# Splitting the block-diagonal key placement of the attention stage between DMA and the scalar engine

A Trainium2 kernel in raw Bass, reviewed for correctness before it was run.

## The reference

~~~python
import numpy as np
import jax
import jax.numpy as jnp
def _softmax(x, axis=-1):
    return jax.nn.softmax(x, axis=axis)
def _gelu(x):
    return jax.nn.gelu(x, approximate=True)
def _silu(x):
    return jax.nn.silu(x)
def _sigmoid(x):
    return jax.nn.sigmoid(x)
def _layernorm(x, axis=-1, eps=1e-05):
    m = jnp.mean(x, axis=axis, keepdims=True)
    v = jnp.var(x, axis=axis, keepdims=True)
    return (x - m) / jnp.sqrt(v + eps)
def _scatter_add(tgt, idx, src, axis=0):
    return tgt.at[idx].add(src)
def _segment_sum(src, seg, n):
    return jax.ops.segment_sum(src, seg, n)
kernel_name = 'mk_perceiver_d1_seqx_r4_e1e522'
def setup_inputs(seed: int=0):
    np.random.seed(seed)
    _w = jnp.asarray
    def _rec_inputs():
        import jax
        import jax.numpy as jnp
        _rk = jax.random.key(seed)
        x = -0.0003929 + 0.9999 * jax.random.normal(jax.random.fold_in(_rk, 1), (64, 64, 256), jnp.float32)
        _lenS = 64 - jax.random.randint(jax.random.fold_in(_rk, 7), (64,), 0, max(1, 64 // 4) + 1, jnp.int32)
        _lenS2 = 256 - jax.random.randint(jax.random.fold_in(_rk, 8), (64,), 0, max(1, 256 // 4) + 1, jnp.int32)
        _ctx_768P = jax.random.normal(jax.random.fold_in(_rk, 11), (64, 16, 192), jnp.float32)
        _ctx_768c = jax.random.dirichlet(jax.random.fold_in(_rk, 511), 0.3 * jnp.ones((16,), jnp.float32), (64, 256))
        _ctx_768t = jnp.einsum('bsk,bkd->bsd', _ctx_768c, _ctx_768P)
        _ctx_768t = _ctx_768t * jax.lax.rsqrt(jnp.mean(jnp.square(_ctx_768t)) + 1e-12) * 0.953939
        ctx_768 = -7.36909e-05 + 0.999899 * (_ctx_768t + 0.3 * jax.random.normal(jax.random.fold_in(_rk, 611), (64, 256, 192), jnp.float32))
        return (x, ctx_768)
    x, ctx_768 = _rec_inputs()
    def _L0_xattn_setup():
        import jax, jax.numpy as jnp
        import numpy as np
        EPS = 1e-08
        key = jax.random.key(seed)
        kv, kt, k1, k2, k3, k4 = jax.random.split(key, 6)
        B, S = (16, 256)
        VD, TD, H = (256, 192, 128)
        visual_features = jax.random.normal(kv, (B, S, VD), dtype=jnp.float32)
        text_features = jax.random.normal(kt, (B, S, TD), dtype=jnp.float32)
        Wv = jax.random.normal(k1, (H, VD), dtype=jnp.float32) * (1.0 / np.sqrt(VD))
        bv = jax.random.normal(k2, (H,), dtype=jnp.float32) * 0.01
        Wt = jax.random.normal(k3, (H, TD), dtype=jnp.float32) * (1.0 / np.sqrt(TD))
        bt = jax.random.normal(k4, (H,), dtype=jnp.float32) * 0.01
        return {'visual_features': visual_features, 'text_features': text_features, 'Wv': Wv, 'bv': bv, 'Wt': Wt, 'bt': bt}
    _L0_xattn_all = _L0_xattn_setup()
    _L0_xattn_in = {k: v for k, v in _L0_xattn_all.items() if k in ('Wv', 'bv', 'Wt', 'bt')}
    del _L0_xattn_all
    def _L0_attn_setup():
        import jax, jax.numpy as jnp
        import numpy as np
        D_MODEL = 256
        NUM_HEADS = 16
        HEAD_DIM = D_MODEL // NUM_HEADS
        B, S = (2, 512)
        EPS = 1e-08
        key = jax.random.key(seed)
        ks = jax.random.split(key, 9)
        sc = 1.0 / np.sqrt(D_MODEL)
        return {'x': jax.random.normal(ks[0], (B, S, D_MODEL), jnp.float32), 'wq': jax.random.normal(ks[1], (D_MODEL, D_MODEL), jnp.float32) * sc, 'bq': jax.random.normal(ks[2], (D_MODEL,), jnp.float32) * 0.01, 'wk': jax.random.normal(ks[3], (D_MODEL, D_MODEL), jnp.float32) * sc, 'bk': jax.random.normal(ks[4], (D_MODEL,), jnp.float32) * 0.01, 'wv': jax.random.normal(ks[5], (D_MODEL, D_MODEL), jnp.float32) * sc, 'bv': jax.random.normal(ks[6], (D_MODEL,), jnp.float32) * 0.01, 'wo': jax.random.normal(ks[7], (D_MODEL, D_MODEL), jnp.float32) * sc, 'bo': jax.random.normal(ks[8], (D_MODEL,), jnp.float32) * 0.01}
    _L0_attn_all = _L0_attn_setup()
    _L0_attn_in = {k: v for k, v in _L0_attn_all.items() if k in ('wq', 'bq', 'wk', 'bk', 'wv', 'bv', 'wo', 'bo')}
    del _L0_attn_all
    def _L0_ffn_setup():
        import jax, jax.numpy as jnp
        import numpy as np
        B, S, D, E, F = (2, 512, 256, 14, 512)
        key = jax.random.key(seed)
        k = jax.random.split(key, 4)
        h = jax.random.normal(k[0], (B, S, D), dtype=jnp.float32)
        router_w = jax.random.normal(k[1], (D, E), dtype=jnp.float32) * 0.02
        w1 = jax.random.uniform(k[2], (E, D, F), dtype=jnp.float32, minval=-1.0, maxval=1.0) * float(np.sqrt(6.0 / D))
        w2 = jax.random.uniform(k[3], (E, F, D), dtype=jnp.float32, minval=-1.0, maxval=1.0) * float(np.sqrt(6.0 / F))
        b1 = jnp.zeros((E, F), dtype=jnp.float32)
        b2 = jnp.zeros((E, D), dtype=jnp.float32)
        return {'h': h, 'router_w': router_w, 'w1': w1, 'b1': b1, 'w2': w2, 'b2': b2}
    _L0_ffn_all = _L0_ffn_setup()
    _L0_ffn_in = {k: v for k, v in _L0_ffn_all.items() if k in ('router_w', 'w1', 'b1', 'w2', 'b2')}
    del _L0_ffn_all
    return {'x': x, 'ctx_768': ctx_768, 'L0_xattn_Wv': _L0_xattn_in['Wv'], 'L0_xattn_bv': _L0_xattn_in['bv'], 'L0_xattn_Wt': _L0_xattn_in['Wt'], 'L0_xattn_bt': _L0_xattn_in['bt'], 'L0_attn_wq': _L0_attn_in['wq'], 'L0_attn_bq': _L0_attn_in['bq'], 'L0_attn_wk': _L0_attn_in['wk'], 'L0_attn_bk': _L0_attn_in['bk'], 'L0_attn_wv': _L0_attn_in['wv'], 'L0_attn_bv': _L0_attn_in['bv'], 'L0_attn_wo': _L0_attn_in['wo'], 'L0_attn_bo': _L0_attn_in['bo'], 'L0_ffn_router_w': _L0_ffn_in['router_w'], 'L0_ffn_w1': _L0_ffn_in['w1'], 'L0_ffn_b1': _L0_ffn_in['b1'], 'L0_ffn_w2': _L0_ffn_in['w2'], 'L0_ffn_b2': _L0_ffn_in['b2']}
def reference(x, ctx_768, L0_xattn_Wv, L0_xattn_bv, L0_xattn_Wt, L0_xattn_bt, L0_attn_wq, L0_attn_bq, L0_attn_wk, L0_attn_bk, L0_attn_wv, L0_attn_bv, L0_attn_wo, L0_attn_bo, L0_ffn_router_w, L0_ffn_w1, L0_ffn_b1, L0_ffn_w2, L0_ffn_b2):
    import jax
    import jax.numpy as jnp
    def _L0_xattn_ref(visual_features, text_features, Wv, bv, Wt, bt):
        import jax, jax.numpy as jnp
        import numpy as np
        EPS = 1e-08
        v = jnp.einsum('bsd,hd->bsh', visual_features, Wv) + bv
        t = jnp.einsum('bsd,hd->bsh', text_features, Wt) + bt
        dots = jnp.einsum('bih,bjh->bij', v, t)
        vn = jnp.linalg.norm(v, axis=-1)
        tn = jnp.linalg.norm(t, axis=-1)
        denom = jnp.maximum(vn[:, :, None] * tn[:, None, :], EPS)
        return dots / denom
    def _L0_attn_ref(x, wq, bq, wk, bk, wv, bv, wo, bo):
        import jax, jax.numpy as jnp
        import numpy as np
        D_MODEL = 256
        NUM_HEADS = 16
        HEAD_DIM = D_MODEL // NUM_HEADS
        B, S = (2, 512)
        EPS = 1e-08
        b, s, d = x.shape
        h, hd = (NUM_HEADS, HEAD_DIM)
        def proj(w, bias):
            return (jnp.einsum('bsd,ed->bse', x, w) + bias).reshape(b, s, h, hd).transpose(0, 2, 1, 3)
        q = proj(wq, bq)
        k = proj(wk, bk)
        v = proj(wv, bv)
        scores = jnp.einsum('bhqd,bhkd->bhqk', q, k) / np.sqrt(hd)
        attn = jax.nn.softmax(scores, axis=-1)
        o = jnp.einsum('bhqk,bhkd->bhqd', attn, v)
        v_norm_sq = jnp.sum(v * v, axis=-1, keepdims=True)
        align = jnp.sum(o * v, axis=-1, keepdims=True) / (v_norm_sq + EPS)
        o = o - align * v
        o = o.transpose(0, 2, 1, 3).reshape(b, s, d)
        return jnp.einsum('bsd,ed->bse', o, wo) + bo
    def _L0_ffn_ref(h, router_w, w1, b1, w2, b2):
        import jax, jax.numpy as jnp
        import numpy as np
        B, S, D, E, F = (2, 512, 256, 14, 512)
        Bb, Ss, Dd = h.shape
        x = h.reshape(-1, Dd)
        logits = x @ router_w
        assignments = jnp.argmax(logits, axis=-1)
        probs = jax.nn.softmax(logits, axis=-1)
        weights = jnp.take_along_axis(probs, assignments[:, None], axis=1)[:, 0]
        hid = jnp.einsum('nd,edf->nef', x, w1) + b1
        hid = jax.nn.gelu(hid, approximate=False)
        all_out = jnp.einsum('nef,efd->ned', hid, w2) + b2
        sel = jnp.take_along_axis(all_out, assignments[:, None, None], axis=1)[:, 0, :]
        moe_out = (sel * weights[:, None]).reshape(Bb, Ss, Dd)
        return moe_out
    x = x + _L0_xattn_ref(_layernorm(x, axis=-1), ctx_768, L0_xattn_Wv, L0_xattn_bv, L0_xattn_Wt, L0_xattn_bt)
    x = x + _L0_attn_ref(_layernorm(x, axis=-1), L0_attn_wq, L0_attn_bq, L0_attn_wk, L0_attn_bk, L0_attn_wv, L0_attn_bv, L0_attn_wo, L0_attn_bo)
    x = x + _L0_ffn_ref(_layernorm(x, axis=-1), L0_ffn_router_w, L0_ffn_w1, L0_ffn_b1, L0_ffn_w2, L0_ffn_b2)
    return x
_drawn_inputs = setup_inputs
def setup_inputs(seed=0):
    import zlib
    import numpy as np
    out = dict(_drawn_inputs(seed))
    spreads = {'L0_ffn_b1': (0.0, 0.68), 'L0_ffn_b2': (0.0, 0.676)}
    factors = {'L0_xattn_bv': 21.271,
     'L0_xattn_bt': 46.176,
     'L0_attn_bq': 8.0,
     'L0_attn_bk': 64.0,
     'L0_attn_bv': 3.406,
     'L0_attn_bo': 2.911}
    for name, (base, spread) in spreads.items():
        noise = np.random.default_rng([zlib.crc32(name.encode()), seed]).standard_normal(out[name].shape)
        drawn = base * np.exp(spread * noise) if base else spread * noise
        out[name] = jnp.asarray(drawn.astype(out[name].dtype))
    for name, factor in factors.items():
        out[name] = (out[name] * factor).astype(out[name].dtype)
    return out
~~~

## The kernel before

This version passed the check below.

Parts that the change does not touch are left out, as marked.

~~~python
from contextlib import ExitStack
import numpy as np
import concourse.bass as bass
from concourse import mybir
F32 = mybir.dt.float32
BF16 = mybir.dt.bfloat16
U32 = mybir.dt.uint32
I32 = mybir.dt.int32
ALU = mybir.AluOpType
ACT = mybir.ActivationFunctionType
AX = mybir.AxisListType
P = 128
B, S, D = 64, 64, 256
SC, DC, H = 256, 192, 128
NH, HD = 16, 16
E, F = 14, 512
NTOK = B * S
NT = NTOK // P
CK = DC // 2
KC = D // P
FC = F // P
HC = P // HD
NPAIR = NH // 2
VW = 2 * (HD + 1)
EW = KC * F + FC * D
NSLOT = NTOK // P + E - 1
EVEN = -(-(NTOK // P + E // 2) // 4) * 4
REGION = NTOK + P
PAD0 = 8
REC = 264
R_RSTD, R_MEAN, R_VAR, R_PROB, R_TOK = D, D + 1, D + 2, D + 3, D + 4
NOWHERE = 1 << 20
LN_EPS, ATT_EPS, COS_EPS = 1e-5, 1e-8, 1e-8
ZEROED, CONSTS = 8, 11
LO, HI = 8, 28
TURN = 4
def need(engine, semaphore, value, most=None):
# ... lines 38 to 42 left out
    engine.wait_ge(semaphore, value)
def run_steps(engine, step, first, last, lo=LO, hi=HI, turn=TURN):
    for i in range(first, lo):
        step(i, i % turn)
    with engine.Fori(0, (hi - lo) // turn) as n:
        for k in range(turn):
            step(n * turn + (lo + k), (lo + k) % turn)
    for i in range(hi, last):
        step(i, i % turn)
def live(t):
    return not isinstance(t, int) or 0 <= t < NT
def run_slots(engine, step, first, last, used_tab):
    run_steps(engine, lambda i, k: step(i, k, (0, EVEN)), first, EVEN + last, LO, EVEN - 4)
    used = engine.value_load(used_tab[0:1, 0:1], min_val=0, max_val=NSLOT)
    with engine.If(used > EVEN):
        for i in range(EVEN + first, NSLOT + last):
            step(i, i % 4, (EVEN, NSLOT))
def within(t, part):
    return not isinstance(t, int) or part[0] <= t < part[1]
def arrivals(t, slot, ring, each):
    if isinstance(t, int):
        return each * (t // ring + 1)
    return (t - slot) * (each // ring) + each
def build(nc, x, ctxT, wvT, wtT, xbv, xbt, wqT, wkT, avT, woT, bq, bk, bv, bo, routerT, weights, b1T, b2, out):
    routed = nc.dram_tensor("routed", ((E + 1) * REGION, REC), F32).ap()
    ctx = ExitStack()
    with ctx:
        def sb(name, shape, dtype=F32):
            return ctx.enter_context(nc.sbuf_tensor(name, shape, dtype))
        def sem(name):
            return ctx.enter_context(nc.semaphore(name))
        W = sb("W", [P, E * EW])
# ... lines 75 to 112 left out
        arena = sb("arena", [P, 10560])
        kd = arena[:, 0:4096].rearrange("p (s c b j) -> p s c b j", s=2, c=KC, b=2)
        prob = arena[:, 4096:6144].rearrange("p (s j) -> p s j", s=2)
        probT = arena[:, 6144:8192].rearrange("p (s j) -> p s j", s=2)
# ... lines 117 to 131 left out
        qT = sb("qT", [P, 2, KC * P])
        kT = sb("kT", [P, 2, KC * P])
        v_s = sb("v_s", [P, 4, D])
        v_swap = sb("v_swap", [P, 2, D])
# ... lines 136 to 148 left out
        vareps3 = sb("vareps3", [P, 1])
        x3n = sb("x3n", [P, 2, D])
        x3T = sb("x3T", [P, 2, D])
        rec = sb("rec", [P, 4, REC])
        logit = sb("logit", [P, 2, E])
        top8 = sb("top8", [P, 8])
        arg8 = sb("arg8", [P, 8], U32)
        argf = sb("argf", [P, 2, 1])
        ntop = sb("ntop", [P, 2, 1])
        onehot = sb("onehot", [P, 2, E], BF16)
        earlier = sb("earlier", [P, 2, E], BF16)
        expl = sb("expl", [P, E])
        lsum = sb("lsum", [P, 2, 1])
        ranked = sb("ranked", [P, E])
        rank = sb("rank", [P, 1])
        posf = sb("posf", [P, 1])
        pos = sb("pos", [P, 4, 1], U32)
        counts = sb("counts", [NSLOT, E])
        plan_i = sb("plan_i", [NSLOT, E], I32)
        ends = sb("ends", [NSLOT, 2, PAD0 + E])
        origin = sb("origin", [NSLOT, E + 1])
        rise = sb("rise", [NSLOT, E])
        passed = sb("passed", [NSLOT, E])
        risen = sb("risen", [NSLOT, E])
        slot_e = sb("slot_e", [NSLOT, 1])
        slot_b = sb("slot_b", [NSLOT, 1])
        expert_tab = sb("expert_tab", [1, NSLOT], I32)
        base_tab = sb("base_tab", [1, NSLOT], I32)
        used_tab = sb("used_tab", [1, 1], I32)
        psum = ctx.enter_context(nc.psum_tensor("psum", [P, 8 * 512], F32))
        def bank(n, width=512):
            return psum[:, n * 512:n * 512 + width]
        x_in = [sem(f"x_in{n}") for n in range(4)]
        ctx_in = [sem(f"ctx_in{n}") for n in range(4)]
        kd_in = [sem(f"kd_in{n}") for n in range(2)]
        swap_in = [sem(f"swap_in{n}") for n in range(2)]
        rec_out = [sem(f"rec_out{n}") for n in range(4)]
        rec_in = [sem(f"rec_in{n}") for n in range(4)]
        y_out = [sem(f"y_out{n}") for n in range(4)]
        names = """
            first_made
            a_consts_in consts_in zeroed consts_made vd_ones weights_in b2_in pads_out
            a_stats_raw a_stats a_vareps a_rstd a_xn a_xT_psum a_xT t_psum t_sbuf v_psum v_sbuf
            vnorm_psum vnorm_sbuf norms_psum dots_psum norms_sbuf norms_inv cos_sbuf tok_sum
            stats_raw stats_ok vareps_ok rstd_ok xn_ok xT_psum xT_ok qk_psum k_ok q_ok
            val_psum val_ok vv_ok vvsum_raw rvv_raw rvv_ok vd_ok s_psum smax_ok centred exp_ok pT_psum pT_ok
            o_psum rsum_ok on_ok ov_ok dot_ok coef_ok along_ok of_ok oT_psum oT_ok wo_psum x3_ok
            bo_added stats3_raw stats3_ok vareps3_ok rstd3_ok x3n_ok x3T_psum x3T_ok l_psum logit_ok
            top_ok arg_ok argf_ok ntop_ok onehot_ok earlier_ok lsum_ok token_ok rank_psum ranked_ok rank_ok
            posf_ok pos_ok count_psum plan columns_ok rows_psum plan_ok
            g_token g_xg g_xT_psum g_xT g_h_psum g_h g_hT_psum g_hT g_y_psum g_ysum g_y
        """.split()
        s = {n: sem(n) for n in names}
        block = ctx.enter_context(nc.Block())
        @block.sync
        def _(sp):
            rest = [(wq_s[:, :, :], wqT), (wk_s[:, :, :], wkT), (av_s[:, :, :], avT), (wo_s[:, :, :], woT),
                    (rt_s[:, :, :], routerT), (bq_s[:, :], bq), (bk_s[:, :], bk), (b1_s[:, :], b1T),
                    (bv_s[:, :], bv.broadcast_to([P, D])), (bo_s[:, :], bo.broadcast_to([P, D]))]
            def load_tokens(i, k):
                if isinstance(i, int) and i == 4:
                    for to, source in rest:
                        sp.dma_start(to, source).then_inc(s["consts_in"], 16)
                need(sp, x_in[k], arrivals(i - 4, k, 4, 16))
                sp.dma_start(rows(i), x[bass.ds(i * P, P), :]).then_inc(x_in[k], 16)
                need(sp, s["t_psum"], i - 3)
                sp.dma_start(ctx_in_sb[0:CK, k], ctxT[bass.ds(i, 1)].rearrange("o p c j -> (o p) c j"))\
                    .then_inc(ctx_in[k], 16)
            run_steps(sp, load_tokens, 0, NT)
            sp.wait_ge(s["consts_made"], CONSTS)
            sp.dma_start(routed.rearrange("(e r) c -> r e c", r=REGION)[0:P],
                         pad_rec[:, :].unsqueeze(1).broadcast_to([P, E + 1, REC])).then_inc(s["pads_out"], 16)
            sp.wait_ge(s["zeroed"], ZEROED)
            sp.wait_ge(s["cos_sbuf"], NT)
            def load_expert(e):
                sp.dma_start(W[:, e * EW:(e + 1) * EW].rearrange("p (h j) -> p h j", h=2),
                             weights[2 * e:2 * e + 2].rearrange("h p j -> p h j")).then_inc(s["weights_in"], 16)
            def attention_moves(i, k):
                p = k % 2
                if live(i):
                    need(sp, s["s_psum"], i - 1)
                if not isinstance(i, int):
                    half = i - LO
                    sp.dma_start(W[:, bass.ds(half * (EW // 2), EW // 2)],
                                 weights[bass.ds(half, 1)].rearrange("o p j -> (o p) j")).then_inc(s["weights_in"], 16)
                elif i == HI:
                    sp.wait_ge(s["x3_ok"], 16)
                    load_expert(E - 4)
                    load_expert(E - 3)
                elif i == HI + 2:
                    sp.wait_ge(s["x3_ok"], 24)
                    load_expert(E - 2)
                if live(i):
                    need(sp, s["k_ok"], i + 1)
                    for h in range(HC):
                        r = slice(h * HD, (h + 1) * HD)
                        sp.dma_start(kd[r, p, :, :, h * S:(h + 1) * S].rearrange("p c b j -> p (c b) j"),
                                     kT[r, p, :].rearrange("p (n j) -> p n j", j=S)).then_inc(kd_in[p], 16)
                    need(sp, s["val_ok"], i + 1)
                    need(sp, s["vd_ok"], i - 1)
                    for b in range(2):
                        sp.dma_start(v_swap[(1 - b) * S:(2 - b) * S, p, :], v_s[b * S:(b + 1) * S, k, :])\
                            .then_inc(swap_in[p], 16)
            run_steps(sp, attention_moves, 0, NT)
            sp.wait_ge(s["x3_ok"], NT)
            load_expert(E - 1)
            sp.dma_start(b2_s, b2.broadcast_to([P, E * D])).then_inc(s["b2_in"], 16)
            sp.wait_ge(s["plan_ok"], 3)
            sp.wait_ge(s["pads_out"], 16)
            for r in range(4):
                sp.wait_ge(rec_out[r], arrivals(NT - 4 + r, r, 4, 16))
            def load_slot(i, k, part):
                need(sp, s["g_y"], i - 3)
                need(sp, s["g_token"], i - 3)
                at = sp.value_load(base_tab[0:1, bass.ds(i, 1)], min_val=0, max_val=E * REGION)
                sp.dma_start(slot_rec[:, k, :], routed[bass.ds(at, P), :]).then_inc(rec_in[k], 16)
                if isinstance(i, int) and i == part[1] - 1:
                    for t in range(i - 3, i + 1):
                        sp.wait_ge(y_out[t % 4], arrivals(t, t % 4, 4, 16))
            run_slots(sp, load_slot, 0, 0, used_tab)
        @block.gpsimd
        def _(pool):
            for tile, value in ((ident, 0.0), (mhalf, -0.5), (eps, LN_EPS), (ones, 1.0)):
                pool.memset(tile[:], value).then_inc(s["first_made"], 1)
            pool.wait_ge(s["first_made"], 4)
            pool.affine_select(out=ident[:, :], in_=ident[:, :], compare_op=ALU.not_equal, fill=1.0, base=0,
                               pattern=[[-1, P]], channel_multiplier=1).then_inc(s["first_made"], 1)
            def later_consts(i):
                if i < 4:
                    pool.memset(arena[:, i * 1024:(i + 1) * 1024], 0.0).then_inc(s["zeroed"], 1)
                elif i < 6:
                    half = 2 * NPAIR * VW
                    pool.memset(arena[:, 8192 + (i - 4) * half:8192 + (i - 3) * half], 0.0).then_inc(s["zeroed"], 1)
                    pool.memset((rec, pad_rec)[i - 4][:], 0.0).then_inc(s["zeroed"], 1)
                elif i == 6:
                    for tile, value in ((before16, 1.0), (zero_u, 0), (ones16, 1.0), (earlier, 1.0)):
                        pool.memset(tile[:], value).then_inc(s["consts_made"], 1)
                    pool.wait_ge(s["consts_made"], 4)
                    pool.affine_select(out=before16[:, :], in_=before16[:, :], compare_op=ALU.is_gt, fill=0.0, base=0,
                                       pattern=[[1, P]], channel_multiplier=-1).then_inc(s["consts_made"], 1)
# ... lines 289 to 311 left out
            def attention_step(i, k):
# ... lines 313 to 333 left out
                if live(y):
                    need(pool, s["coef_ok"], y + 1)
                    v_y = v_s[:, (k - 3) % 4, :].rearrange("p (h d) -> p h d", h=NH)
                    pool.tensor_tensor(along[:, :].rearrange("p (h d) -> p h d", h=NH), v_y,
                                       coef[:, :].unsqueeze(2).broadcast_to([P, NH, HD]), ALU.mult)\
                        .then_inc(s["along_ok"], 1)
                if live(x):
# ... lines 341 to 343 left out
                if live(i):
                    need(pool, s["val_ok"], i + 1)
                    need(pool, s["vvsum_raw"], i)
                    pool.tensor_tensor(vv[:, :], v_s[:, k % 4, :], v_s[:, k % 4, :], ALU.mult).then_inc(s["vv_ok"], 1)
                if live(n):
                    p = k % 2
# ... lines 350 to 365 left out
            def expert_step(i, k, part):
# ... lines 367 to 370 left out
                if within(t, part):
                    need(pool, rec_in[r], arrivals(t, r, 4, 16))
                    if not isinstance(t, int) or t >= 4:
                        need(pool, y_out[r], arrivals(t - 4, r, 4, 16))
                    pool.tensor_tensor(token_of[:, r, :], slot_rec[:, r, R_TOK:R_TOK + 1].bitcast(U32), zero_u[:, :],
                                       ALU.add).then_inc(s["g_token"], 1)
# ... lines 377 to 383 left out
        def _(dve):
            dve.wait_ge(s["first_made"], 5)
            def ones_of_values():
                dve.wait_ge(s["zeroed"], ZEROED)
                for q in range(2):
                    for b in range(2):
                        dve.memset(vd[0:S, q, b, :, HD:HD + 1], 1.0).then_inc(s["vd_ones"], 1)
                        dve.memset(vd[S:P, q, b, :, VW - 1:VW], 1.0).then_inc(s["vd_ones"], 1)
                dve.memset(ends[:, :, :], 0.0).then_inc(s["vd_ones"], 1)
            def context_step(i, k):
                t, n, u = i + 1, i + 2, i - 2
                p, q = (k + 1) % 2, k % 2
                if live(n):
                    need(dve, x_in[(k + 2) % 4], arrivals(n, (k + 2) % 4, 4, 16))
                    need(dve, s["a_vareps"], n - 1)
                    dve.bn_stats(stats[:, q, :], rows(n)).then_inc(s["a_stats_raw"], 1)
# ... lines 400 to 417 left out
            def attention_step(i, k):
                t, n, u, y, w, z = i + 1, i + 2, i - 1, i - 3, i - 4, i - 5
                r, zp, zr = (k - 4) % 4, (k - 5) % 2, (k - 5) % 4
                o_ps = bank(7, NH * (HD + 1)).rearrange("p (h d) -> p h d", h=NH)
                if live(w):
                    need(dve, s["wo_psum"], w + 1)
                    need(dve, s["bo_added"], w + 1)
                    if not isinstance(w, int) or w >= 4:
                        need(dve, rec_out[r], arrivals(w - 4, r, 4, 16))
                    dve.tensor_tensor(rec[:, r, 0:D], bank(6, D), rows(w), ALU.add).then_inc(s["x3_ok"], 1)
                if live(y):
                    need(dve, s["o_psum"], y + 1)
                    dve.reciprocal(rsum[:, :], o_ps[:, :, HD]).then_inc(s["rsum_ok"], 1)
                if live(w):
                    need(dve, s["x3_ok"], w + 1)
# ... lines 433 to 444 left out
                if live(y):
                    need(dve, s["rsum_ok"], y + 1)
                    dve.tensor_tensor(o_n[:, :].rearrange("p (h d) -> p h d", h=NH), o_ps[:, :, 0:HD],
                                      rsum[:, :].unsqueeze(2).broadcast_to([P, NH, HD]), ALU.mult)\
                        .then_inc(s["on_ok"], 1)
                if live(z):
# ... lines 451 to 468 left out
                if live(i):
                    need(dve, s["val_psum"], i + 1)
                    need(dve, s["along_ok"], i - 3)
                    dve.tensor_tensor(v_s[:, k % 4, :], bank(6, D), bv_s[:, :], ALU.add).then_inc(s["val_ok"], 1)
                if live(y):
                    need(dve, s["ov_ok"], y + 1)
                    dve.tensor_reduce(dot[:, :], ov[:, :].rearrange("p (h d) -> p h d", h=NH), AX.X, ALU.add)\
                        .then_inc(s["dot_ok"], 1)
                    need(dve, s["dot_ok"], y + 1)
                    need(dve, s["rvv_ok"], y + 1)
                    dve.tensor_tensor(coef[:, :], dot[:, :], rvv[:, (k - 3) % 4, :], ALU.mult).then_inc(s["coef_ok"], 1)
                if live(u):
                    need(dve, s["vv_ok"], u + 1)
                    dve.tensor_reduce(vvsum[:, :], vv[:, :].rearrange("p (h d) -> p h d", h=NH), AX.X, ALU.add)\
                        .then_inc(s["vvsum_raw"], 1)
                if live(n):
                    q = k % 2
# ... lines 486 to 516 left out
                if live(u):
                    need(dve, s["vvsum_raw"], u + 1)
                    dve.tensor_scalar(vvsum[:, :], vvsum[:, :], ATT_EPS, None, ALU.add).then_inc(s["rvv_raw"], 1)
                s_ps = psum[:, 0:NH * S].rearrange("p (h j) -> p h j", h=NH)
                if live(u):
                    need(dve, s["s_psum"], u + 1)
                    dve.tensor_reduce(smax[:, :], s_ps, AX.X, ALU.max).then_inc(s["smax_ok"], 1)
                if live(z):
                    need(dve, s["lsum_ok"], z + 1)
# ... lines 526 to 528 left out
                if live(u):
                    need(dve, s["rvv_raw"], u + 1)
                    dve.reciprocal(rvv[:, (k - 1) % 4, :], vvsum[:, :]).then_inc(s["rvv_ok"], 1)
                if live(w):
                    need(dve, s["logit_ok"], w + 1)
                if live(u):
                    need(dve, s["smax_ok"], u + 1)
                    need(dve, s["pT_psum"], u - 1)
                    dve.tensor_tensor(prob[:, (k - 1) % 2, :].rearrange("p (h j) -> p h j", h=NH), s_ps,
                                      smax[:, :].unsqueeze(2).broadcast_to([P, NH, S]), ALU.subtract)\
                        .then_inc(s["centred"], 1)
            run_steps(dve, context_step, -2, NT - 1)
            dve.wait_ge(s["a_vareps"], NT - 1)
# ... lines 542 to 599 left out
            def expert_step(i, k, part):
                t, u = i + 1, i - 1
                if within(t, part):
                    r = (k + 1) % 4
                    need(dve, rec_in[r], arrivals(t, r, 4, 16))
                    need(dve, s["g_xT_psum"], t - 1)
                    dve.tensor_scalar(xg[:, r % 2, :], slot_rec[:, r, 0:D], slot_rec[:, r, R_MEAN:R_MEAN + 1],
# ... lines 607 to 611 left out
                if within(u, part):
# ... lines 613 to 619 left out
                    if not isinstance(u, int) or u >= 4:
                        need(dve, y_out[r], arrivals(u - 4, r, 4, 16))
                    dve.scalar_tensor_tensor(yout[:, r, :], ysum[:, p, :], slot_rec[:, r, R_PROB:R_PROB + 1],
                                             slot_rec[:, r, 0:D], ALU.mult, ALU.add).then_inc(s["g_y"], 1)
            run_slots(dve, expert_step, -1, 1, used_tab)
        @block.scalar
        def _(act):
            for to, source in ((wt_s[:, :, :], wtT), (wv_s[:, :, :], wvT), (xbv_s[:, :], xbv), (xbt_s[:, :], xbt)):
                act.dma_start(to, source).then_inc(s["a_consts_in"], 16)
            act.preload_act_table(ACT.Sqrt)
            act.wait_ge(s["a_consts_in"], 64)
            def context_step(i, k):
                t, p, n, u, q = i, k % 2, i + 1, i - 1, (k - 1) % 2
                if live(t):
                    need(act, s["v_psum"], t + 1)
                    need(act, s["dots_psum"], t - 1)
                    act.activation(vsq[:, p, :], bank(1, P), ACT.Square, bias=xbv_s[:, 0:1])
                    act.activation(vT[:, p, :], bank(1, P), ACT.Identity, bias=xbv_s[:, 0:1]).then_inc(s["v_sbuf"], 1)
                if live(n):
                    need(act, s["a_xT_psum"], n + 1)
                    need(act, s["v_psum"], n - 1)
                    act.activation(xnT[:, q, :], bank(0, D), ACT.Copy).then_inc(s["a_xT"], 1)
                if live(t):
                    need(act, s["t_psum"], t + 1)
                    act.activation(tT[:, p, :], bank(2 + p), ACT.Identity, bias=xbt_s[:, 0:1])
                    act.activation(tsq[:, p, :], bank(2 + p), ACT.Square, bias=xbt_s[:, 0:1]).then_inc(s["t_sbuf"], 1)
                if live(u):
                    need(act, s["norms_psum"], u + 1)
                    need(act, s["norms_inv"], u - 1)
                    act.activation(norm[:, q, :], bank(4 + q, SC), ACT.Sqrt).then_inc(s["norms_sbuf"], 1)
                if live(t):
                    need(act, s["vnorm_psum"], t + 1)
                    act.activation(vnorm[:, p, :], bank(0)[:, 2 * P:3 * P], ACT.Copy).then_inc(s["vnorm_sbuf"], 1)
            run_steps(act, context_step, -1, NT + 1)
            def attention_step(i, k):
                p, t, u, v, y, w, z = k % 2, i + 1, i - 1, i - 2, i - 3, i - 4, i - 5
                if live(z):
                    zp = (k - 5) % 2
                    need(act, s["ntop_ok"], z + 1)
                    need(act, s["pos_ok"], z - 1)
                    act.activation(expl[:, :], logit[:, zp, :], ACT.Exp, bias=ntop[:, zp, :], accum_out=lsum[:, zp, :])\
                        .then_inc(s["lsum_ok"], 1)
                if live(i):
                    need(act, s["qk_psum"], i + 1)
                    if not isinstance(i, int) or i >= 2:
                        need(act, kd_in[p], arrivals(i - 2, p, 2, 128))
                    for c in range(KC):
                        last = act.activation(kT[:, p, c * P:(c + 1) * P], bank(4)[:, c * P:(c + 1) * P],
                                              ACT.Identity, bias=bk_s[:, c:c + 1])
                    last.then_inc(s["k_ok"], 1)
                if live(w):
                    need(act, s["x3T_psum"], w + 1)
                    need(act, s["l_psum"], w - 1)
                    act.activation(x3T[:, p, :], bank(5, D), ACT.Copy).then_inc(s["x3T_ok"], 1)
                if live(v):
                    need(act, s["pT_psum"], v + 1)
                    need(act, s["o_psum"], v - 1)
                    act.activation(probT[:, p, :], psum[:, 1024:2048], ACT.Copy).then_inc(s["pT_ok"], 1)
                if live(i):
                    need(act, s["s_psum"], i - 1)
                    for c in range(KC):
                        last = act.activation(qT[:, p, c * P:(c + 1) * P], bank(4)[:, (KC + c) * P:(KC + c + 1) * P],
                                              ACT.Identity, bias=bq_s[:, c:c + 1])
                    last.then_inc(s["q_ok"], 1)
                if live(u):
                    q, r = (k - 1) % 2, (k - 1) % 4
                    need(act, swap_in[q], arrivals(u, q, 2, 32))
                    need(act, s["o_psum"], u - 1)
                    def heads(tile, odd):
                        return tile.rearrange("p (n o d) -> p n o d", n=NPAIR, o=2)[:, :, odd]
                    act.activation(vd[0:S, q, 0, :, 0:HD], heads(v_s[0:S, r, :], 0), ACT.Copy)
                    act.activation(vd[S:P, q, 0, :, HD + 1:VW - 1], heads(v_swap[S:P, q, :], 1), ACT.Copy)
                    act.activation(vd[0:S, q, 1, :, 0:HD], heads(v_swap[0:S, q, :], 0), ACT.Copy)
                    act.activation(vd[S:P, q, 1, :, HD + 1:VW - 1], heads(v_s[S:P, r, :], 1), ACT.Copy)\
                        .then_inc(s["vd_ok"], 1)
                if live(y):
                    q = (k - 3) % 2
                    need(act, s["oT_psum"], y + 1)
                    need(act, s["wo_psum"], y - 1)
                    act.activation(oT[:, q, :], bank(5, D), ACT.Copy).then_inc(s["oT_ok"], 1)
                if live(t):
                    need(act, s["xT_psum"], t + 1)
                    need(act, s["val_psum"], t - 1)
                    act.activation(xnT[:, 1 - p, :], bank(5, D), ACT.Copy).then_inc(s["xT_ok"], 1)
                if live(u):
                    q = (k - 1) % 2
                    need(act, s["centred"], u + 1)
                    act.activation(prob[:, q, :], prob[:, q, :], ACT.Exp, scale=HD ** -0.5).then_inc(s["exp_ok"], 1)
            attention_step(-1, 3)
            act.preload_act_table(ACT.Exp)
            act.wait_ge(s["consts_in"], 16 * 10)
            act.wait_ge(s["vd_ones"], 9)
            run_steps(act, attention_step, 0, NT + 5)
            act.preload_act_table(ACT.Gelu)
            act.wait_ge(s["plan_ok"], 3)
            def expert_step(i, k, part):
                t = i + 1
                if within(t, part):
                    q = (k + 1) % 2
                    need(act, s["g_xT_psum"], t + 1)
                    need(act, s["g_h_psum"], t - 1)
                    act.activation(xgT[:, q, :], bank(6 + q, D), ACT.Copy).then_inc(s["g_xT"], 1)
                if within(i, part):
                    p = k % 2
                    e = act.value_load(expert_tab[0:1, bass.ds(i, 1)], min_val=0, max_val=E - 1)
                    need(act, s["g_hT_psum"], i + 1)
                    need(act, s["g_y_psum"], i - 1)
                    for f in range(FC):
                        last = act.activation(hidT[:, p, f * P:(f + 1) * P], bank(4 + p)[:, f * P:(f + 1) * P], ACT.Gelu,
                                              bias=b1_s[:, bass.ds(e * FC + f, 1)])
                    last.then_inc(s["g_hT"], 1)
            run_slots(act, expert_step, -1, 0, used_tab)
        @block.tensor
        def _(pe):
            pe.wait_ge(s["a_consts_in"], 64)
            pe.wait_ge(s["first_made"], 5)
            def turn(tile, source, signal):
                for c in range(KC):
                    mm = pe.transpose(tile[:, c * P:(c + 1) * P], source[:, c * P:(c + 1) * P], ident[:, :])
                mm.then_inc(signal, 1)
            def context_step(i, k):
                t, p, n, u, q = i, k % 2, i + 1, i - 1, (k - 1) % 2
                if live(t):
# ... lines 743 to 747 left out
                    mm.then_inc(s["v_psum"], 1)
                    need(pe, ctx_in[k], arrivals(t, k, 4, 16))
                    need(pe, s["t_sbuf"], t - 1)
                    for c in range(2):
                        mm = pe.matmul(bank(2 + p), wt_s[:, c, :], ctx_in_sb[0:CK, k, c, :], start=c == 0, stop=c == 1)
                    mm.then_inc(s["t_psum"], 1)
                if live(n):
                    need(pe, s["a_xn"], n + 1)
                    need(pe, s["vnorm_sbuf"], n - 1)
                    turn(bank(0), xn[:, q, :], s["a_xT_psum"])
                if live(u):
                    need(pe, s["t_sbuf"], u + 1)
                    need(pe, s["vnorm_sbuf"], u + 1)
                    need(pe, s["norms_sbuf"], u - 1)
                    for b in range(2):
                        h = slice(b * S, (b + 1) * S)
                        mm = pe.matmul(bank(4 + q, SC)[h, :], vnorm[:, q, h], tsq[:, q, b * SC:(b + 1) * SC],
                                       start=True, stop=True)
                    mm.then_inc(s["norms_psum"], 1)
                    need(pe, s["cos_sbuf"], u - 1)
                    for b in range(2):
                        h = slice(b * S, (b + 1) * S)
                        mm = pe.matmul(bank(6 + q, SC)[h, :], vT[:, q, h], tT[:, q, b * SC:(b + 1) * SC],
                                       start=True, stop=True)
                    mm.then_inc(s["dots_psum"], 1)
                if live(t):
                    need(pe, s["a_xT"], n + 1, NT)
                    need(pe, s["v_sbuf"], t + 1)
                    pe.matmul(bank(0)[:, 2 * P:3 * P], ones[:, :], vsq[:, p, :], start=True, stop=True)\
                        .then_inc(s["vnorm_psum"], 1)
            run_steps(pe, context_step, -1, NT + 1)
            pe.wait_ge(s["consts_in"], 16 * 10)
            pe.wait_ge(s["consts_made"], CONSTS)
            pe.wait_ge(s["norms_sbuf"], NT)
            def attention_step(i, k):
                p, t, u, v, y, w, z = k % 2, i + 1, i - 1, i - 2, i - 3, i - 4, i - 5
                def scores(c):
                    q = (k - 1) % 2
                    for b in range(2):
                        h = slice(b * S, (b + 1) * S)
                        mm = pe.matmul(bank(c)[h, :], qT[:, q, c * P + b * S:c * P + (b + 1) * S], kd[:, q, c, b, :],
                                       start=True, stop=True)
                    return mm
                def first_scores():
                    if live(u):
                        q = (k - 1) % 2
                        need(pe, kd_in[q], arrivals(u, q, 2, 128))
                        need(pe, s["q_ok"], u + 1)
                        need(pe, s["centred"], u)
                        scores(0)
                def second_scores():
                    if live(u):
                        scores(1).then_inc(s["s_psum"], 1)
                early = isinstance(i, int) and i == NT
                if early:
                    first_scores()
                    second_scores()
                if live(i):
                    need(pe, s["xT_ok"], i + 1)
                    need(pe, s["q_ok"], i)
                    for m, weight in enumerate((wk_s, wq_s)):
                        for c in range(KC):
                            at = (m * KC + c) * P
                            for d in range(KC):
                                mm = pe.matmul(bank(4)[:, at:at + P], weight[:, d, c * P:(c + 1) * P],
                                               xnT[:, p, d * P:(d + 1) * P], start=d == 0, stop=d == KC - 1)
                    mm.then_inc(s["qk_psum"], 1)
                if live(v):
                    need(pe, s["exp_ok"], v + 1)
                    need(pe, s["pT_ok"], v)
                    for n in range(NPAIR):
                        mm = pe.transpose(psum[:, 1024 + n * P:1024 + (n + 1) * P], prob[:, p, n * P:(n + 1) * P],
                                          ident[:, :])
                    mm.then_inc(s["pT_psum"], 1)
                if live(i):
                    need(pe, s["val_ok"], i)
                    need(pe, s["x3_ok"], i - 3)
                    for d in range(KC):
                        mm = pe.matmul(bank(6, D), xnT[:, p, d * P:(d + 1) * P], av_s[:, d, :], start=d == 0,
                                       stop=d == KC - 1)
                    mm.then_inc(s["val_psum"], 1)
                if live(w):
                    need(pe, s["x3n_ok"], w + 1)
                    need(pe, s["oT_ok"], w + 1)
                    need(pe, s["xT_ok"], i + 1, NT)
                    turn(bank(5), x3n[:, p, :], s["x3T_psum"])
                if not early:
                    first_scores()
                if live(z):
                    zp = (k - 5) % 2
                    need(pe, s["val_ok"], i + 1, NT)
                    need(pe, s["earlier_ok"], z)
                    need(pe, s["onehot_ok"], z + 1)
                    pe.matmul(bank(6)[:, 320:320 + E], before16[:, :], onehot[:, zp, :], start=True, stop=False)
                    pe.matmul(bank(6)[:, 320:320 + E], ones16[:, :], earlier[:, zp, :], start=False, stop=True)\
                        .then_inc(s["rank_psum"], 1)
                if live(w):
                    need(pe, s["x3T_ok"], w + 1)
                    need(pe, s["val_ok"], i + 1, NT)
                    for d in range(KC):
                        mm = pe.matmul(bank(6)[:, 352:352 + E], x3T[:, p, d * P:(d + 1) * P], rt_s[:, d, :],
# ... lines 849 to 857 left out
                if live(v):
                    need(pe, s["pT_ok"], v + 1)
                    need(pe, s["vd_ok"], v + 1)
                    need(pe, s["on_ok"], v)
                    for n in range(NPAIR):
                        for b in range(2):
                            h = slice(b * S, (b + 1) * S)
                            mm = pe.matmul(bank(7)[h, n * VW:(n + 1) * VW], probT[:, p, n * P + b * S:n * P + (b + 1) * S],
                                           vd[:, p, b, n, :], start=True, stop=True)
# ... lines 867 to 872 left out
                if live(y):
                    need(pe, s["x3_ok"], y)
                    need(pe, s["val_ok"], i + 1, NT)
                    need(pe, s["oT_ok"], y + 1)
                    need(pe, s["logit_ok"], w + 1, NT)
# ... lines 878 to 957 left out
def kernel(**inputs):
# ... lines 959 to 962 left out
    args = {n: nc.dram_tensor(n, a.shape, F32, kind="ExternalInput").ap() for n, a in arrays.items()}
    args["out"] = nc.dram_tensor("out", (NTOK, D), F32, kind="ExternalOutput").ap()
# ... lines 965 to 968 left out
~~~

## The change

Each attention step scatters the keys of 16 heads into the block-diagonal tile `kd` so that one matmul scores eight heads at once. Eight small SBUF-to-SBUF DMAs per step did all of it. The four blocks that start at partitions 0, 32, 64 and 96 are now copied by the scalar engine, and only the four odd blocks stay on DMA. A new semaphore `kd_ok` tells the tensor engine that the copied half is in place, and the `kd_in` counts drop from 128 to 64 per step.

~~~diff
--- before.py
+++ after.py
@@ -190,9 +190,9 @@
             a_consts_in consts_in zeroed consts_made vd_ones weights_in b2_in pads_out
             a_stats_raw a_stats a_vareps a_rstd a_xn a_xT_psum a_xT t_psum t_sbuf v_psum v_sbuf
             vnorm_psum vnorm_sbuf norms_psum dots_psum norms_sbuf norms_inv cos_sbuf tok_sum
             stats_raw stats_ok vareps_ok rstd_ok xn_ok xT_psum xT_ok qk_psum k_ok q_ok
-            val_psum val_ok vv_ok vvsum_raw rvv_raw rvv_ok vd_ok s_psum smax_ok centred exp_ok pT_psum pT_ok
+            val_psum val_ok vv_ok vvsum_raw rvv_raw rvv_ok vd_ok kd_ok s_psum smax_ok centred exp_ok pT_psum pT_ok
             o_psum rsum_ok on_ok ov_ok dot_ok coef_ok along_ok of_ok oT_psum oT_ok wo_psum x3_ok
             bo_added stats3_raw stats3_ok vareps3_ok rstd3_ok x3n_ok x3T_psum x3T_ok l_psum logit_ok
             top_ok arg_ok argf_ok ntop_ok onehot_ok earlier_ok lsum_ok token_ok rank_psum ranked_ok rank_ok
             posf_ok pos_ok count_psum plan columns_ok rows_psum plan_ok
@@ -239,9 +239,9 @@
                     sp.wait_ge(s["x3_ok"], 24)
                     load_expert(E - 2)
                 if live(i):
                     need(sp, s["k_ok"], i + 1)
-                    for h in range(HC):
+                    for h in range(1, HC, 2):
                         r = slice(h * HD, (h + 1) * HD)
                         sp.dma_start(kd[r, p, :, :, h * S:(h + 1) * S].rearrange("p c b j -> p (c b) j"),
                                      kT[r, p, :].rearrange("p (n j) -> p n j", j=S)).then_inc(kd_in[p], 16)
                     need(sp, s["val_ok"], i + 1)
@@ -661,9 +661,9 @@
                         .then_inc(s["lsum_ok"], 1)
                 if live(i):
                     need(act, s["qk_psum"], i + 1)
                     if not isinstance(i, int) or i >= 2:
-                        need(act, kd_in[p], arrivals(i - 2, p, 2, 128))
+                        need(act, kd_in[p], arrivals(i - 2, p, 2, 64))
                     for c in range(KC):
                         last = act.activation(kT[:, p, c * P:(c + 1) * P], bank(4)[:, c * P:(c + 1) * P],
                                               ACT.Identity, bias=bk_s[:, c:c + 1])
                     last.then_inc(s["k_ok"], 1)
@@ -691,8 +691,14 @@
                     act.activation(vd[S:P, q, 0, :, HD + 1:VW - 1], heads(v_swap[S:P, q, :], 1), ACT.Copy)
                     act.activation(vd[0:S, q, 1, :, 0:HD], heads(v_swap[0:S, q, :], 0), ACT.Copy)
                     act.activation(vd[S:P, q, 1, :, HD + 1:VW - 1], heads(v_s[S:P, r, :], 1), ACT.Copy)\
                         .then_inc(s["vd_ok"], 1)
+                if live(i):
+                    for h in range(0, HC, 2):
+                        r = slice(h * HD, (h + 1) * HD)
+                        last = act.activation(kd[r, p, :, :, h * S:(h + 1) * S],
+                                              kT[r, p, :].rearrange("p (c b j) -> p c b j", c=KC, b=2), ACT.Copy)
+                    last.then_inc(s["kd_ok"], 1)
                 if live(y):
                     q = (k - 3) % 2
                     need(act, s["oT_psum"], y + 1)
                     need(act, s["wo_psum"], y - 1)
@@ -790,10 +796,11 @@
                     return mm
                 def first_scores():
                     if live(u):
                         q = (k - 1) % 2
-                        need(pe, kd_in[q], arrivals(u, q, 2, 128))
+                        need(pe, kd_in[q], arrivals(u, q, 2, 64))
                         need(pe, s["q_ok"], u + 1)
+                        need(pe, s["kd_ok"], u + 1)
                         need(pe, s["centred"], u)
                         scores(0)
                 def second_scores():
                     if live(u):
~~~

## The check

The check is the build for the chip, then a run in the instruction-level simulator with its race detector on. The run must end, and the outputs must be finite and agree with the reference within bounds. The ways it can end:

A. it passes
B. a data race: two accesses to the same memory (SBUF, PSUM or DRAM) that nothing orders, a PSUM bank conflict among them
C. a semaphore race: a wait that different increments can meet, or an increment or clear that is not ordered with a wait and can change what the wait sees
D. deadlock or hang: instructions wait on each other for ever, whether the build finds the cycle, the simulator stops, or the run times out
E. NaN or inf turns up in an output or on the way
F. wrong values: finite, but they differ from the reference by more than the check allows
G. a read of memory that was never written or still holds another tile's data, or an access out of bounds
H. the build refuses the kernel: no space, an operand or instruction that the hardware rules do not allow, or a check of the builder such as low-precision accumulation
I. the chip stops the program with an error

## The review, before the run

**DMA counts.** `for h in range(1, HC, 2)` issues four DMAs, so a slot gains 4 × 16 = 64 per use. `arrivals(i - 2, p, 2, 64)` gives 64 at i = 2 and 128 at i = 4. Inside the `Fori`, (t − slot) · 32 + 64 gives the same numbers. The tensor engine's `arrivals(u, q, 2, 64)` agrees. The next group on a slot is issued only after `k_ok`, which follows the scalar engine's wait for the previous group, so no two groups share a count in flight.

**`kd_ok`.** It rises once per live step. The tensor engine's `need(pe, s["kd_ok"], u + 1)` in step i needs i, which step i−1 of the scalar engine supplies. This also holds for the early call at i == NT, which needs 32.

**Cycles.** Before the copies in step i−1 the scalar engine waits for `s_psum` at i−2, `o_psum` at i−3, `swap_in` for token i−2, and the `pT_psum` and `x3T_psum` of tensor step i−1. The tensor engine raises all of these except `swap_in` before `first_scores` of step i, and `swap_in` comes from sync step i−2. No cycle found.

**Reuse of `kd`.** The copies overwrite slot p, last read by the scores of token i−2. `need(act, s["s_psum"], i - 1)` stands before the qT activations, earlier in the same step, and `s_psum` is raised by the second and last half of the scores. Safe. The DMA half keeps its own `need(sp, s["s_psum"], i - 1)`. The two halves touch disjoint partitions and columns.

**Zero background.** The scalar engine waits for `vd_ones` at 9, and the vector engine raises those after `zeroed`. The off-diagonal zeros are therefore ordered before the copies.

**Shapes and operand rules.** `kd[r, p, :, :, h * S:(h + 1) * S]` is [16, 2, 2, 64], and `kT[r, p, :]` viewed as (c b j) is the same. Both start on the same partition, a multiple of 32. The values are fp32 through `Copy`, so they do not change. One more semaphore stays below the 256 on the core, of which some are reserved.

**Reuse of `kT`.** The DMA readers are covered by `kd_in`. The scalar engine's own reads of token i−2 precede the new write in one in-order queue, a write-after-read. The kernel already leaves that case unguarded by a wait of its own on the vector engine, with `vvsum`.

**Read of `kT` by the copies.** The writer is the scalar engine, in `last = act.activation(kT[:, p, c * P:(c + 1) * P], ...)`, which raises `k_ok`. The new reader is also the scalar engine, later in the same step. The added block opens with `if live(i):` and goes straight to the activations, with no `need(act, s["k_ok"], i + 1)`.

Program order alone is not completion. The Trainium skill's page "VectorE: DVE Perf Modes" reports stale same-engine reads after writes, including a ScalarE accumulator output used as the next op's scale. The kernel follows the same rule elsewhere: `dot_ok` between two vector instructions, `rsum_ok` and `vvsum_raw` even with other work in between, and `first_made` before the in-place `affine_select` on GpSimd. The earlier scalar code shown never read its own output through memory, so it had no need of such a wait.

An indirect order was sought in the waits between write and read:
- `x3T_psum` w+1, `l_psum` w−1, `pT_psum` v+1, `o_psum` v−1 and u−1, and `s_psum` i−1 come from tensor work that depends only on keys of earlier tokens.
- `swap_in` for u = i−1 comes from sync step i−1, which waited for `k_ok` at i. The copies need i+1.

None of them carries `k_ok` i+1. Eight scalar instructions sit between write and read when every stage is live, and only three at i = 0 (two for qT, one for oldest work absent). They make stale data unlikely but create no ordering edge. This place deserves the least trust: a race detector that works by semaphore order reports write `kT` against read `kT` at the first live step. The remaining doubt is whether it accepts the queue order of one engine.

A 21%, B 71%, C 1%, D 2%, E 0.5%, F 2%, G 1%, H 1%, I 0.5%

Forecast: B

## The result

The version failed with a data race.

~~~text
RaceCondition: Single-core race (core 0)
READ(kT) without proper synchronization with prior op WRITE(kT) which is Activation instruction #230, but this READ is only synchronized with Activation instructions through #229.
Prior Instruction I-4254 : ACT Activation wait:S[qk_psum]>=1 out=[dt.float32@kT_set:[[512, 128], [1, 128]]] in=[dt.float32@psum_set+2048:[[4096, 128], [1, 128]], dt.float32@bk_s_set:[[2, 128], [1, 1]], 1, 0] func=ActivationFunctionType.Identity 
Current Instruction I-4258 : ACT Activation out=[dt.float32@arena_set:[[10560, 16], [512, 4], [1, 64]]] in=[dt.float32@kT_set:[[512, 16], [1, 256]], 0, 1, 0] func=ActivationFunctionType.Copy 
~~~

## The repair

A later version passed the same check. Against the failing version:

~~~diff
--- before.py
+++ after.py
@@ -687,18 +687,19 @@
                     need(act, s["o_psum"], u - 1)
                     def heads(tile, odd):
                         return tile.rearrange("p (n o d) -> p n o d", n=NPAIR, o=2)[:, :, odd]
                     act.activation(vd[0:S, q, 0, :, 0:HD], heads(v_s[0:S, r, :], 0), ACT.Copy)
                     act.activation(vd[S:P, q, 0, :, HD + 1:VW - 1], heads(v_swap[S:P, q, :], 1), ACT.Copy)
                     act.activation(vd[0:S, q, 1, :, 0:HD], heads(v_swap[0:S, q, :], 0), ACT.Copy)
                     act.activation(vd[S:P, q, 1, :, HD + 1:VW - 1], heads(v_s[S:P, r, :], 1), ACT.Copy)\
                         .then_inc(s["vd_ok"], 1)
                 if live(i):
+                    need(act, s["k_ok"], i + 1)
                     for h in range(0, HC, 2):
                         r = slice(h * HD, (h + 1) * HD)
                         last = act.activation(kd[r, p, :, :, h * S:(h + 1) * S],
                                               kT[r, p, :].rearrange("p (c b j) -> p c b j", c=KC, b=2), ACT.Copy)
                     last.then_inc(s["kd_ok"], 1)
                 if live(y):
                     q = (k - 3) % 2
                     need(act, s["oT_psum"], y + 1)
                     need(act, s["wo_psum"], y - 1)
~~~

## Why

**The lines.** The change adds this block to the scalar engine's `attention_step`:

`if live(i):`
`    for h in range(0, HC, 2):`
`        last = act.activation(kd[r, p, :, :, h * S:(h + 1) * S], kT[r, p, :]..., ACT.Copy)` (view shortened)

It reads `kT[:, p]`, which the same engine wrote earlier in the same step through `last = act.activation(kT[:, p, c * P:(c + 1) * P], ...)`, and no wait for that write stands between. Before the change the only readers of `kT` in the code shown were the sync engine's DMAs, and they wait with `need(sp, s["k_ok"], i + 1)`. Four of the eight readers moved to another engine, and that wait did not move with them.

**How the message comes about.** The prior instruction, I-4254, carries `wait:S[qk_psum]>=1`, so it belongs to i = 0. Its input is `psum_set+2048`, which is bank 4 at column 0, and its bias is column 0 of `bk_s`. It is therefore the c = 0 key activation.

At i = 0 the stages u, v, y, w and z are not live. The scalar engine then emits the c = 0 and c = 1 key activations, the c = 0 and c = 1 query activations, and the first copy. That is I-4254 to I-4258, and I-4258 is the message's current instruction. Its input `kT_set:[[512, 16], [1, 256]]` is 16 partitions by 256 columns, and its output is 16 partitions of `arena`, as the h = 0 copy should have.

Across those five instructions the only semaphore wait that can link the engine to its own past is `qk_psum`, placed at the write itself. Its chain runs back through the tensor engine to `xT_ok`, raised in `attention_step(-1, 3)`, before the write. Hence the read is ordered after Activation instructions "through #229", while the write is #230. The c = 1 write is just as unordered, since the copy reads all 256 columns. Later trips lack the wait too, but the run stopped at the first.

**The repair.** One line is added: `need(act, s["k_ok"], i + 1)`, before the copy loop. `k_ok` is raised by the completion of the c = 1 key activation, once per live step, so the value i + 1 can only mean that this step's keys are written. The tool counts one engine's instructions as a sequence ("through #229"), so a wait on the c = 1 activation covers c = 0 as well, and the passing run confirms that this is accepted.

This is a real ordering edge and not a way of quieting the check. It cannot hang, because the increment stands earlier in the same engine's code and depends on nothing after the wait. One wait serves all four copies.

**What has nothing to do with it.** The DMA loop `range(1, HC, 2)`, the two `arrivals(..., 2, 64)` counts, and `kd_ok` with its wait on the tensor engine stand unchanged in the version that passed.

The later overwrite of `kT` is ordered too. The key activation of step i+2 waits for `qk_psum` at i + 3. The tensor engine raises that after its step i+1 has waited for `kd_ok` at i + 1.

**Not settled.** Which instruction #229 is does not follow from the message. No run shows whether the values were ever stale.

## On a chip

The skill page "VectorE: DVE Perf Modes" says that the pipeline drain does not make a same-engine read-after-write safe, and reports stale reads on trn2, a ScalarE accumulator output used as the next op's scale among them. It also reports that one intervening DVE op removed the stale read. Here two query activations stand between the last key write and the first copy even at i = 0, so harm is possible but not shown; if it came, stale keys would enter `kd` and give wrong scores with no error.

## The review in hindsight

The forecast and the named place were right. The step that decided it was to look for the writer of the copies' input, find the same engine, and then go through every wait between write and read asking whether it carried `k_ok` i+1. That search turned a bare suspicion into a claim about the missing edge, and the tool reported that pair at the first live step, as predicted.

Two details were loose. The review says "only three at i = 0 (two for qT, one for oldest work absent)". The number fits only when counted from the c = 0 write, and the third instruction is the c = 1 key activation. From the last key write there are two, while the "eight" beside it is counted from the last write.

The review also rests the scalar engine's later overwrite of `kT` on its in-order queue alone, and likens it to a case that the kernel leaves "unguarded" by a wait of its own on the vector engine. The code orders it: `need(pe, s["kd_ok"], u + 1)` in one tensor step comes before the `qk_psum` that lets the scalar engine write the slot again. Neither slip touches the conclusion.

## What to carry to other kernels

When work moves from a DMA queue to the engine that produced its input, carry the producer's wait along: the old reader's wait on `k_ok` is still needed when reader and writer share an engine. Instruction order and a few instructions in between are not an ordering edge for the race detector between compute instructions of the scalar, vector or GpSimd engine, and the skill page on the Vector engine says that AWS's compiler treats a same-engine read-after-write as needing a semaphore. For each new read, name the semaphore raised by the last write or by a later compute instruction of its engine, and find a wait, direct or through another engine, that carries its present value, or, where reader and writer share an engine, an explicit drain between them.
